# A change to a kernel

A Trainium2 kernel in raw Bass. Each change is traced through the code before it is run; then its result is given, and at the end why.

## The inputs

From the reference program:

~~~python
kernel_name = 'mk_gps_d2_gnn_r32_a1d1ba'
~~~

The reference program's inputs, by name, type and shape:

~~~text
x: float32 [3125, 256]
src: int32 [50000]
dst: int32 [50000]
edge_attr_3: float32 [50000, 3]
L0_gnn_W: float32 [256, 256]
L0_gnn_a_src: float32 [8, 32]
L0_gnn_a_dst: float32 [8, 32]
L0_gnn_edge_W: float32 [256, 3]
L0_gnn_edge_b: float32 [256]
L0_gnn_bias: float32 [256]
L0_mix_wq: float32 [256, 256]
L0_mix_wk: float32 [256, 256]
L0_mix_wv: float32 [256, 256]
L0_mix_wo: float32 [256, 256]
L0_mix_bo: float32 [256]
L0_mix_ln_k_g: float32 [64]
L0_mix_ln_k_b: float32 [64]
L0_mix_ln_v_g: float32 [64]
L0_mix_ln_v_b: float32 [64]
L0_ffn_gate_w: float32 [256, 8]
L0_ffn_gate_b: float32 [8]
L0_ffn_w1: float32 [8, 256, 1024]
L0_ffn_b1: float32 [8, 1024]
L0_ffn_w2: float32 [8, 1024, 256]
L0_ffn_b2: float32 [8, 256]
L1_gnn_W1: float32 [256, 512]
L1_gnn_att_src1: float32 [4, 128]
L1_gnn_att_dst1: float32 [4, 128]
L1_gnn_b1: float32 [512]
L1_gnn_W2: float32 [512, 256]
L1_gnn_att_src2: float32 [1, 256]
L1_gnn_att_dst2: float32 [1, 256]
L1_gnn_b2: float32 [256]
L1_mix_W_qkv: float32 [256, 384]
L1_mix_W_out: float32 [128, 256]
L1_mix_b_out: float32 [256]
L1_ffn_router_w: float32 [32, 256]
L1_ffn_router_b: float32 [32]
L1_ffn_W1: float32 [32, 256, 64]
L1_ffn_b1: float32 [32, 64]
L1_ffn_W2: float32 [32, 64, 256]
L1_ffn_b2: float32 [32, 256]
~~~

## The kernel

This version passes the check below. Parts that the changes do not touch are left out, as marked.

~~~python
from contextlib import ExitStack
import concourse.bass as bass
from concourse import mybir
F32 = mybir.dt.float32
BF16 = mybir.dt.bfloat16
I32 = mybir.dt.int32
ALU = mybir.AluOpType
ACT = mybir.ActivationFunctionType
AX = mybir.AxisListType.X
P = 128
N = 3125
D = 256
E = 50000
NT = -(-N // P)
# ... lines 15 to 17 left out
EB = 256
NB = -(-E // EB)
W = NB + NT - 1
SUB = EB // P
WS = W * SUB
# ... lines 23 to 28 left out
MH, MD = 4, 64
E0, F0 = 8, 1024
CAP = -(-5 * N // (4 * E0))
H1, DH1 = 4, 128
E1, F1 = 32, 64
LH, LD = 4, 32
T1 = (NPAD - E1) // P + E1
ENC_ROWS = 3 * (3 * 3 + 1)
# ... lines 37 to 42 stand in the diff
    def sbuf(self, name, shape, dt=F32):
        return self.stack.enter_context(self.nc.sbuf_tensor(name, shape, dt))
    def dram(self, name, shape, dt=F32):
        return self.nc.dram_tensor(name, shape, dt, kind="Internal").ap()
class Stage:
    def __init__(self, prog, name):
        self.prog, self.nc, self.name = prog, prog.nc, name
# ... lines 50 to 52 left out
    def sem(self, name):
        s = self.nc.alloc_semaphore(f"{self.name}_{name}")
        self.sems.append(s)
        return s
    def sem_sw(self, name):
        return self.nc.alloc_semaphore(f"{self.name}_{name}")
    def sbuf(self, name, shape, dt=F32):
        return self.stack.enter_context(self.nc.sbuf_tensor(f"{self.name}_{name}", shape, dt))
    def psum(self, name, shape, dt=F32):
        return self.stack.enter_context(self.nc.psum_tensor(f"{self.name}_{name}", shape, dt))
# ... lines 63 to 73 left out
        self.prog.used = self.sems
        return False
def split3(step, out, value, rest):
    dve = step.engine
    step(dve.tensor_copy(out[0], value))
    step(dve.tensor_tensor(rest[0], value, out[0], ALU.subtract))
    step(dve.tensor_copy(out[1], rest[0]))
    step(dve.tensor_tensor(rest[1], rest[0], out[1], ALU.subtract))
    step(dve.tensor_copy(out[2], rest[1]))
class Steps:
    def __init__(self, engine, sem):
        self.engine, self.sem, self.n = engine, sem, 0
# ... lines 86 to 89 left out
def edge_items(prog, K, x, dst):
    with Stage(prog, "items") as st:
# ... lines 92 to 97 left out
        count = st.sbuf("count", [P, NT - 1])
# ... lines 99 to 127 left out
        first = carve(8)
# ... lines 129 to 136 left out
        s_ident = st.sem("ident")
# ... lines 138 to 141 left out
        s_count = st.sem("count")
        s_total = st.sem("total")
        s_gather = st.sem_sw("gather")
        s_rows = st.sem("rows")
# ... lines 146 to 149 left out
        s_turn = st.sem("turn")
        s_turned = st.sem("turned")
        s_srcf = st.sem("srcf")
        s_zero = st.sem("zero")
# ... lines 154 to 156 left out
        block = st.block()
# ... lines 158 to 186 left out
        def _(act):
            act.wait_ge(s_parts, 6)
            for k in range(ENC_ROWS // 3):
                act.dma_start(K.attr_parts[k].rearrange("(c p e) -> p c e", c=WC, p=WP), attr_parts[:, :, k, :]).then_inc(s_stored, 16)
            act.wait_ge(s_stored, 16 * (ENC_ROWS // 3))
# ... lines 192 to 216 left out
            def step(ins):
                n[0] += 1
                ins.then_inc(s_dve, 1)
                dve.wait_ge(s_dve, n[0])
# ... lines 221 to 293 left out
        total, gap, within = (st.sbuf(n, [P, NT]) for n in ("total", "gap", "within"))
# ... lines 295 to 297 left out
        ps = st.psum("ps", [P, U, 4, P])
        s_stats, s_mom, s_std, s_rstd = st.sem("stats"), st.sem("mom"), st.sem("std"), st.sem("rstd")
        s_xn, s_turn, s_free = st.sem("xn"), st.sem("turn"), st.sem("free")
        block = st.block()
        @block.gpsimd
        def _(pool):
            st.clear_stale(pool)
# ... lines 305 to 338 left out
        def _(pe):
            for t in range(NT):
                pe.wait_ge(s_xn, t + 1)
                if t >= U:
                    pe.wait_ge(s_free, t - U + 1)
                pe.transpose(ps[:, t % U, 0, :], K.xn[:, t, 0:P], K.ident[:, :])
                pe.transpose(ps[:, t % U, 1, :], K.xn[:, t, P:D], K.ident[:, :]).then_inc(s_turn, 1)
# ... lines 346 to 351 left out
        after = K.xn[:, 2:4, :].rearrange("p t d -> p (t d)")[:, 0:L].bitcast(I32)
# ... lines 353 to 362 left out
        hot = st.sbuf("hot", [P, P])
        count = st.sbuf("count", [P, P])
# ... lines 365 to 373 left out
        ps_n = st.psum("ps_n", [P, P])
        s_in, s_copy, s_dve, s_fall, s_sum, s_flag, s_tri = (st.sem(n) for n in ("in", "copy", "dve", "fall", "sum", "flag", "tri"))
        s_read, s_sent, s_load, s_store = (st.sem_sw(n) for n in ("read", "sent", "load", "store"))
        s_hot, s_mm, s_used, s_rank, s_step, s_split = (st.sem(n) for n in ("hot", "mm", "used", "rank", "step", "split"))
        block = st.block()
# ... lines 379 to 499 left out
def project_l0(prog, K, A):
    R = DH0 + 1
# ... lines 502 to 530 left out
        block = st.block()
# ... lines 532 to 621 left out
            def step(ins):
                n[0] += 1
                ins.then_inc(s_dve, 1)
                dve.wait_ge(s_dve, n[0])
# ... lines 626 to 652 left out
def edge_scores_l0(prog, K, A):
    H, C = H0, C0
    with Stage(prog, "score0") as st:
        G, Q, U2 = 2, 5, 2
        GS = G * SUB
        R = ENC_ROWS
        al = K.al[:, 0:WS * H].rearrange("p (s h) -> p s h", h=H)
        near = K.arena_a[:, 0:NT * 3 * (D + H) // 2].bitcast(BF16).rearrange("p (t c d) -> p t c d", t=NT, c=3)
        flat = K.xn[:, :, :].rearrange("p t d -> p (t d)")
        al2 = flat[:, 0:WS * H].rearrange("p (s h) -> p s h", h=H)
        enc = flat[:, WS * H:WS * H + U2 * SUB * D].rearrange("p (u n) -> p u n", u=U2)
        prod = flat[:, WS * H + U2 * SUB * D:WS * H + 2 * U2 * SUB * D].rearrange("p (u n) -> p u n", u=U2)
        rel = st.sbuf("rel", [P, Q, G * EB], BF16)
        hot = st.sbuf("hot", [P, Q, G * EB], BF16)
# ... lines 667 to 672 left out
        rows = K.arena_b[:, 0:Q * GS * (ROW0 + H)].rearrange("p (q k r) -> p q k r", q=Q, k=GS)
        idx = st.sbuf("idx", [P, Q, GS], I32)
        rest = st.sbuf("rest", [P, 2, NT, H])
# ... lines 676 to 678 left out
        s_gath, gathered = K.gath, list(K.gathered)
        s_hot, s_al, s_fin, s_idx, s_terms, s_encw, s_en, s_hd, s_enc, s_prod, s_red = (
            st.sem(n) for n in ("hot", "al", "fin", "idx", "terms", "encw", "en", "hd", "enc", "prod", "red"))
# ... lines 682 to 686 left out
        turns = W // (G * Q)
        block = st.block()
# ... lines 689 to 756 left out
        def _(act):
            def sources(i, q):
                g = i * Q + q
                act.wait_ge(s_al, G * g + G)
                act.activation(idx[:, q, :], K.src_col[:, bass.ds(g * GS, GS)], ACT.Copy).then_inc(s_idx, 1)
# ... lines 762 to 794 left out
        def _(dve):
# ... lines 796 to 821 left out
            dve.sem_inc(s_hot, Q)
            dve.sem_inc(s_al, G * Q)
            dve.sem_inc(s_prod, U2)
            dve.sem_inc(s_red, U2)
# ... lines 826 to 846 left out
            turn(turns - 1, tail=True)
            dve.wait_ge(s_al, W + G * Q)
            dve.wait_ge(s_red, W + U2)
            dve.tensor_tensor(al[:, :, :], al[:, :, :], al2[:, :, :], ALU.add).then_inc(s_fin, 1)
            dve.wait_ge(s_fin, 1)
            turned = flat[:, 0:WS * H].rearrange("p (j c h) -> p j c h", c=C, h=H)
            view = al.rearrange("p (c j) h -> p j c h", c=C)
            for c in range(C):
# ... lines 855 to 883 stand in the diff
            with sp.Fori(0, turns) as i:
                for q in range(Q):
                    g = i * Q + q
                    sp.wait_ge(s_hot, g + 1)
# ... lines 888 to 931 stand in the diff
            def one_hot(i, q):
                g = i * Q + q
                dve.wait_ge(s_load[q], 16 * (i + 1))
# ... lines 935 to 993 stand in the diff
    with Stage(prog, name) as st:
        al = K.al[:, 0:WS * H].rearrange("p (s h) -> p s h", h=H)
        turn = K.xn[:, :, :].rearrange("p t d -> p (t d)")[:, 0:WS * H]
        pen_p = K.arena_a[0:R, 0:L]
        pen_n = K.arena_a[0:R, L:2 * L]
# ... lines 999 to 1002 left out
        ends_row = st.sbuf("ends_row", [1, 2, 2, C, H])
        carry_row = st.sbuf("carry_row", [1, 2, C + 2, H])
        carry = st.sbuf("carry", [R, 2])
        ps_in = st.psum("ps_in", [P, 2, 512])
        ps_row = st.psum("ps_row", [P, 2, 512])
# ... lines 1008 to 1022 stand in the diff
                if g >= 2:
                    pe.wait_ge(s_score, g - 1)
                for j in range(G):
                    ins = pe.transpose(ps_in[0:R, g % 2, j * P:(j + 1) * P],
                                       turn[:, (g * G + j) * R:(g * G + j + 1) * R], K.ident[:, :])
                ins.then_inc(s_turn, 1)
            for d in range(2):
                pe.wait_ge(s_end, d + 1)
                pe.transpose(ps_row[0:1, 0, 0:R], ends[:, d, 0:1], K.ident[0:R, 0:R])
                pe.transpose(ps_row[0:1, 0, R:2 * R], ends[:, d, 1:2], K.ident[0:R, 0:R]).then_inc(s_endrow, 1)
                pe.wait_ge(s_carry, d + 1)
                first = 0 if d == 0 else 2
                pe.transpose(ps_row[0:R, 1, 0:1], carry_row[:, d, first:first + C, :].rearrange("p c h -> p (c h)"),
                             K.ident[0:1, 0:1]).then_inc(s_carried, 1)
# ... lines 1037 to 1055 left out
        def _(act):
            for g in range(turns):
                act.wait_ge(s_turn, g + 1)
                act.activation(score[:, g * G * P:(g + 1) * G * P], ps_in[0:R, g % 2, 0:G * P], ACT.Copy).then_inc(s_score, 1)
            act.wait_ge(s_diff, 1)
            act.activation(score[:, :], score[:, :], ACT.Exp).then_inc(s_exp, 1)
            def put(out, b):
                act.activation(out, ps_in[:, b % 2, 0:G * R].rearrange("p (j c h) -> p c j h", j=G, h=H), ACT.Copy).then_inc(s_out, 1)
# ... lines 1064 to 1066 left out
            if keep_max is not None:
                kept = keep_max.rearrange("p (c j) h -> p c j h", j=J)
# ... lines 1069 to 1071 left out
                act.activation(keep_max[:, :, H], K.last_col[:, :], ACT.Copy).then_inc(s_out, 1)
                act.wait_ge(s_out, 2 * turns + 1)
        @block.vector
        def _(dve):
            n = [0]
            def step(ins):
                n[0] += 1
                ins.then_inc(s_step, 1)
                dve.wait_ge(s_step, n[0])
# ... lines 1081 to 1100 left out
            dve.tensor_tensor(score[:, :], score[:, :], back, ALU.subtract).then_inc(s_diff, 1)
            if keep_max is not None:
                dve.wait_ge(s_diff, 1)
                dve.tensor_scalar(pen_n, pen_n, -1.0 / BIG, None, ALU.mult).then_inc(s_diff, 1)
# ... lines 1105 to 1227 stand in the diff
    with Stage(prog, "sum0") as st:
        Q, U2 = 5, 4
        J = Q * U2
        AHEAD = 2
        al = K.al[:, 0:WS * H].rearrange("p (s h) -> p s h", h=H)
        rows = st.sbuf("rows", [P, Q, SUB, ROW0])
        hot = st.sbuf("hot", [P, Q, SUB, P])
        rel = st.sbuf("rel", [P, Q, SUB])
        ps = st.psum("ps", [P, U2, 512])
        zeros = st.sbuf("zeros", [P, 4 * D])
        blanks = blank.shape[0] // (4 * P)
        s_zeros, s_blank, s_zero = (st.sem(n) for n in ("zeros", "blank", "zero"))
        s_rows = [st.sem(f"rows{q}") for q in range(Q)]
        s_rel, s_hot, s_msg, s_sum, s_acc = (st.sem(n) for n in ("rel", "hot", "msg", "sum", "acc"))
        turns = W // J
        block = st.block()
        @block.sync
        def _(sp):
            with sp.Fori(0, turns) as i:
                for j in range(J):
                    w, q = i * J + j, j % Q
                    sp.wait_ge(s_sum, w + 1)
                    sp.dma_start(rows[:, q, :, :], K.edge_h0[bass.ds(w * EB, EB), :].rearrange("(s p) r -> p s r", p=P)).then_inc(s_rows[q], 16)
        @block.scalar
        def _(act):
# ... lines 1253 to 1255 left out
            with act.Fori(0, turns) as i:
                for j in range(J):
                    w, q = i * J + j, j % Q
                    act.wait_ge(s_sum, w + 1)
                    act.activation(rel[:, q, :], K.rel_col[:, bass.ds(w * SUB, SUB)], ACT.Copy).then_inc(s_rel, 1)
# ... lines 1261 to 1285 left out
        def _(dve):
            def message(i, j):
                w, q = i * J + j, j % Q
                dve.wait_ge(s_rows[q], 16 * (i * (J // Q) + j // Q + 1))
                view = rows[:, q, :, :].rearrange("p s (h r) -> p (s h) r", h=H)
                dve.tensor_tensor(view, view, al[:, bass.ds(w * SUB, SUB), :].rearrange("p s h -> p (s h)").unsqueeze(2).broadcast_to([P, SUB * H, R]),
                                  ALU.mult).then_inc(s_msg, 1)
            def add(i, j):
                w, u = i * J + j, j % U2
                window = dve.value_load(K.window[0:1, bass.ds(w, 1)], min_val=0, max_val=NT - 1)
                dve.wait_ge(s_sum, w + 1 + Q)
                dve.wait_ge(s_acc, w + U2)
                dve.tensor_tensor(acc[:, window, :], acc[:, window, :], ps[:, u, 0:ROW0], ALU.add).then_inc(s_acc, 1)
# ... lines 1299 to 1313 left out
def finish_l0(prog, K, A):
    R = DH0 + 1
    with Stage(prog, "fin0") as st:
# ... lines 1317 to 1319 left out
        ps = st.psum("ps", [P, 4, 512])
        s_b, s_dve, s_mm, s_add = (st.sem(n) for n in ("b", "dve", "mm", "add"))
        acc = K.acc0[:, :, :].rearrange("p t (h r) -> p t h r", r=R)
        block = st.block()
        @block.sync
        def _(sp):
            load_rows(sp, s_b, bias[:, 0, :], A["g0_b"])
            load_rows(sp, s_b, bias[:, 1, :], A["m0_bo"])
        @block.gpsimd
        def _(pool):
            st.clear_stale(pool)
        @block.tensor
        def _(pe):
            for t in range(NT):
                if t >= 4:
                    pe.wait_ge(s_add, t - 3)
                for k in range(2):
                    ins = pe.matmul(ps[:, t % 4, 0:D], lhsT=K.xn_t[:, k, t * P:(t + 1) * P], rhs=K.mix[:, k, :], start=(k == 0), stop=(k == 1))
                ins.then_inc(s_mm, 1)
# ... lines 1339 to 1341 left out
            def step(ins):
                n[0] += 1
                ins.then_inc(s_dve, 1)
                dve.wait_ge(s_dve, n[0])
# ... lines 1346 to 1358 left out
    shape = [P, NT, EX]
# ... lines 1360 to 1382 left out
        logits, tmp, hot, before, placed = (st.sbuf(n, [P, NT, E0]) for n in ("logits", "tmp", "hot", "before", "placed"))
        total, upto = st.sbuf("total", [P, NT, E0]), st.sbuf("upto", [P, NT, E0])
        best, pick, esum, prob, place, kept, slot, far, away = (
            st.sbuf(n, [P, NT]) for n in ("best", "pick", "esum", "prob", "place", "kept", "slot", "far", "away"))
        ps_l = st.psum("ps_l", [P, 512])
        ps_c = st.psum("ps_c", [P, 2, 512])
        s_w, s_const, s_logits, s_dve, s_hot, s_count = (st.sem(n) for n in ("w", "const", "logits", "dve", "hot", "count"))
        s_diff, s_exp, s_slot = (st.sem(n) for n in ("diff", "exp", "slot"))
        s_sent = st.sem_sw("sent")
        s_first = st.sem("first")
        block = st.block()
        @block.sync
        def _(sp):
            sp.dma_start(gw[:, :, :], A["f0_gw"].rearrange("(k p) n -> p k n", p=P)).then_inc(s_w, 16)
            load_rows(sp, s_w, gb[:, :], A["f0_gb"])
            for e in range(2):
                load_expert_l0(sp, A, *expert_weights_l0(K), e, e, s_first)
            sp.wait_ge(s_first, 64)
# ... lines 1401 to 1427 left out
        def _(act):
            act.wait_ge(s_diff, 1)
            act.activation(tmp[:, :, :], tmp[:, :, :], ACT.Exp).then_inc(s_exp, 1)
# ... lines 1431 to 1433 left out
            def step(ins):
                n[0] += 1
                ins.then_inc(s_dve, 1)
                dve.wait_ge(s_dve, n[0])
# ... lines 1438 to 1466 left out
def experts_l0(prog, K, A):
    FC = F0 // P
# ... lines 1469 to 1473 left out
        at = 4 * F0 + 2 * FC * D
        rows = [a[:, at + e * M * D:at + (e + 1) * M * D].rearrange("p (m d) -> p m d", m=M) for e in range(2)]
# ... lines 1476 to 1480 left out
        ps_t = st.psum("ps_t", [P, 2, 512])
# ... lines 1482 to 1487 left out
        block = st.block()
# ... lines 1489 to 1569 left out
        block = st.block()
        @block.gpsimd
        def _(pool):
            st.clear_stale(pool)
            for t in range(NT):
                pool.indirect_dma_start(y[:, t, :], None, K.y_slots, bass.IndirectOffsetOnAxis(ap=K.slot_from[:, t:t + 1], axis=0)).then_inc(s_y[t // U], 16)
# ... lines 1576 to 1578 left out
            def step(ins):
                n[0] += 1
                ins.then_inc(s_dve, 1)
                dve.wait_ge(s_dve, n[0])
# ... lines 1583 to 1593 left out
def project_l1(prog, K, A):
    R = DH1 + 1
# ... lines 1596 to 1605 left out
        block = st.block()
# ... lines 1607 to 1619 left out
        def _(pool):
            st.clear_stale(pool)
            pool.memset(row.rearrange("p u (h r) -> p (u h) r", r=R)[:, :, DH1:R], 1.0).then_inc(s_one, 1)
# ... lines 1623 to 1657 left out
def linear_attention_l1(prog, K, A):
    KD = LH * LD
    with Stage(prog, "mix1") as st:
# ... lines 1661 to 1667 left out
        G = -(-N // 512)
# ... lines 1669 to 1681 left out
        block = st.block()
        @block.sync
        def _(sp):
            sp.dma_start(w[:, :, :], A["m1_wkv"].rearrange("(k p) n -> p k n", p=P)).then_inc(s_w, 16)
            sp.dma_start(wqt[:, :], A["m1_wqt"]).then_inc(s_w, 16)
            sp.dma_start(wo[:, :], A["m1_wo"]).then_inc(s_w, 16)
        @block.gpsimd
        def _(pool):
            st.clear_stale(pool)
# ... lines 1691 to 1765 left out
    shape = [P, NT, H]
# ... lines 1767 to 1783 left out
def middle_l1(prog, K, A):
    R = DH1 + 1
    HW = H1 * DH1
    with Stage(prog, "mid1") as st:
        acc = K.acc1
# ... lines 1789 to 1806 left out
        block = st.block()
# ... lines 1808 to 1885 left out
            def step(ins):
                n[0] += 1
                ins.then_inc(s_dve, 1)
                dve.wait_ge(s_dve, n[0])
# ... lines 1890 to 1912 left out
        acc = K.acc2
# ... lines 1914 to 1916 left out
        ps = st.psum("ps", [P, 4, 512])
        s_b, s_dve, s_f, s_exp, s_mm, s_add = (st.sem(n) for n in ("b", "dve", "f", "exp", "mm", "add"))
        block = st.block()
        @block.sync
        def _(sp):
            load_rows(sp, s_b, bias[:, 0, :], A["g1_b2"])
            load_rows(sp, s_b, bias[:, 1, :], A["m1_bo"])
        @block.gpsimd
        def _(pool):
            st.clear_stale(pool)
        @block.tensor
        def _(pe):
            for t in range(NT):
                if t >= 4:
                    pe.wait_ge(s_add, t - 3)
                for k in range(2):
                    ins = pe.matmul(ps[:, t % 4, 0:D], lhsT=K.xn_t[:, k, t * P:(t + 1) * P], rhs=K.mix[:, k, :], start=(k == 0), stop=(k == 1))
                ins.then_inc(s_mm, 1)
        @block.scalar
        def _(act):
            act.wait_ge(s_f, 1)
            act.activation(f1, f1, ACT.Exp).then_inc(s_exp, 1)
            act.activation(f2, f2, ACT.Exp).then_inc(s_exp, 1)
# ... lines 1940 to 1942 left out
            def step(ins):
                n[0] += 1
                ins.then_inc(s_dve, 1)
                dve.wait_ge(s_dve, n[0])
# ... lines 1947 to 1962 left out
def route_l1(prog, K, A):
    with Stage(prog, "route1") as st:
        shape = [P, NT, E1]
        WIDE = NT * E1
# ... lines 1967 to 1972 left out
        logits, tmp, hot, total = (K.al[:, k * WIDE:(k + 1) * WIDE].rearrange("p (t e) -> p t e", e=E1) for k in range(4))
        upto, before, placed = (K.arena_b[:, k * WIDE:(k + 1) * WIDE].rearrange("p (t e) -> p t e", e=E1) for k in range(3))
        passed = K.arena_b[:, 3 * WIDE:3 * WIDE + T1 * E1].rearrange("p (j e) -> p j e", e=E1)
        best, pick, slot = (st.sbuf(n, [P, NT]) for n in ("best", "pick", "slot"))
        tiles_i, tiles_s = st.sbuf("tiles_i", [P, E1], I32), st.sbuf("tiles_s", [P, E1], I32)
        filled, tiles, ends, first = (st.sbuf(n, [P, E1]) for n in ("filled", "tiles", "ends", "first"))
# ... lines 1979 to 1981 left out
        s_w, s_const, s_logits, s_dve, s_hot, s_count, s_slot = (st.sem(n) for n in ("w", "const", "logits", "dve", "hot", "count", "slot"))
        s_sent = st.sem_sw("sent")
        halves = ((0, 512), (512, WIDE))
        block = st.block()
        @block.sync
        def _(sp):
            sp.dma_start(rw[:, :, :], A["f1_rwt"].rearrange("(k p) n -> p k n", p=P)).then_inc(s_w, 16)
            load_rows(sp, s_w, rb[:, :], A["f1_rb"])
# ... lines 1990 to 2051 left out
def experts_l1(prog, K, A):
    with Stage(prog, "moe1") as st:
        Q, U2 = 4, 2
        sizes = {"rows": D, "w": 2 * F1 + D, "xs_t": 2 * P, "h_t": P, "y": D}
        at, tile = 0, {}
# ... lines 2057 to 2059 left out
        rows, w, xs_t, h_t, y = tile.values()
        w1, w2 = w[:, :, 0:2 * F1], w[:, :, 2 * F1:]
        b1 = st.sbuf("b1", [F1, E1])
        ps_t, ps_h, ps_y = (st.psum(n, [P, U2, 512]) for n in ("ps_t", "ps_h", "ps_y"))
# ... lines 2064 to 2066 left out
        turns = T1 // Q
        block = st.block()
# ... lines 2069 to 2143 left out
        def _(dve):
            def turned(i, q):
# ... lines 2146 to 2186 left out
def combine_l1(prog, K, out):
    with Stage(prog, "join1") as st:
        y = K.xn
        s_y = [st.sem_sw(f"y{c}") for c in range(NT // U)]
        s_sum, s_out = st.sem("sum"), st.sem("out")
        block = st.block()
        @block.gpsimd
        def _(pool):
            st.clear_stale(pool)
            for t in range(NT):
                pool.indirect_dma_start(y[:, t, :], None, K.y_slots1, bass.IndirectOffsetOnAxis(ap=K.slot_to[:, t:t + 1], axis=0)).then_inc(s_y[t // U], 16)
        @block.vector
        def _(dve):
            for c in range(NT // U):
                dve.wait_ge(s_y[c], 16 * U)
                part = y[:, c * U:(c + 1) * U, :]
                dve.tensor_tensor(part, part, K.x[:, c * U:(c + 1) * U, :], ALU.add).then_inc(s_sum, 1)
        @block.sync
        def _(sp):
            for c in range(NT // U):
                sp.wait_ge(s_sum, c + 1)
# ... lines 2208 to 2211 left out
def stages(prog, K, A, out):
# ... lines 2213 to 2217 left out
    segment_softmax(prog, K, "soft0", H0, C0)
# ... lines 2219 to 2221 left out
    route_l0(prog, K, A)
    experts_l0(prog, K, A)
    combine_l0(prog, K)
# ... lines 2225 to 2236 stand in the diff
    layer_norm(prog, K, "ln3")
    route_l1(prog, K, A)
    experts_l1(prog, K, A)
# ... lines 2240 to 2242 left out
def build(nc, A, out):
    with ExitStack() as stack:
        prog = Program(nc, stack)
        K = Keep()
        K.x = prog.sbuf("x", [P, NT, D])
        K.xn = prog.sbuf("xn", [P, NT, D])
        K.xn_t = prog.sbuf("xn_t", [P, 2, NPAD])
        K.ident = prog.sbuf("ident", [P, P])
        K.iota_row = prog.sbuf("iota_row", [P, P])
        K.iota_part = prog.sbuf("iota_part", [P, 1])
        K.eps = prog.sbuf("eps", [P, 1])
        K.src_col = prog.sbuf("src_col", [P, WS], I32)
        K.rel_col = prog.sbuf("rel_col", [P, WS])
        K.last_col = prog.sbuf("last_col", [P, WS])
        K.hi_col = prog.sbuf("hi_col", [P, WS], BF16)
        K.window = prog.sbuf("window", [P, W], I32)
        K.src_s = prog.dram("src_s", [NB, EB], I32)
        K.dst_s = prog.dram("dst_s", [NB, EB], I32)
        K.attr_s = prog.dram("attr_s", [3 * NB, EB])
        K.pair_a, K.pair_b = (prog.dram(f"pair_{n}", [NB * EB, 2], I32) for n in "ab")
        K.attr_a, K.attr_b = (prog.dram(f"attr_{n}", [NB * EB, 3]) for n in "ab")
# ... lines 2264 to 2274 left out
        K.arena_a = prog.sbuf("arena_a", [P, NT * 526])
        K.arena_b = prog.sbuf("arena_b", [P, NT * H0 * (DH0 + 1)])
        K.tab0 = K.arena_b[:, :].rearrange("p (t r) -> p t r", t=NT)
        K.acc0 = K.arena_a[:, 0:NT * H0 * (DH0 + 1)].rearrange("p (t r) -> p t r", t=NT)
        K.al = prog.sbuf("al", [P, WS * (2 * H1 + 1)])
        K.slot_to = prog.sbuf("slot_to", [P, NT], I32)
        K.slot_from = prog.sbuf("slot_from", [P, NT], I32)
        K.gate = prog.sbuf("gate", [P, NT])
# ... lines 2283 to 2296 stand in the diff
    import concourse.bacc as _bacc
    from concourse import mybir as _mybir
    from concourse.bass_utils import run_bass_kernel_spmd as _run
    a = {k: _np.asarray(v) for k, v in inputs.items()}
    slots = NB * EB
    def padded(v, fill):
        return _np.concatenate([v, _np.full((slots - E,) + v.shape[1:], fill, v.dtype)])
# ... lines 2304 to 2341 left out
~~~

## The check

Each version is built for the chip and then run in the instruction-level simulator with its race detector on. The run must end, and the outputs must be finite and agree with the reference within bounds. A version can fail by a data race, a semaphore race, a deadlock, NaN or inf, wrong values, a read of memory that it has not written, or a refusal by the build. The simulator fills memory that was never written with NaN and refuses most reads of bytes that still belong to an earlier tile.

## Change 1, to the kernel above

~~~diff
--- before.py
+++ after.py
@@ -37,6 +37,10 @@
 SPLITS0 = 2 * 5 + 7
 C0, C1, C2 = 11, 22, 110
 ROW0 = H0 * (DH0 + 1)
+STAGED = list(range(3, W, 4))
+EARLY = {H1: 55, 1: 48}
+KQ = 5
+HELD_AT = 2 * (WS // C1) * P
 class Program:
     def __init__(self, nc, stack):
         self.nc, self.stack, self.used = nc, stack, []
@@ -855,29 +859,58 @@
                 ins = dve.scalar_tensor_tensor(turned[:, :, c, :], view[:, :, c, :], NEG_SLOPE, view[:, :, c, :], ALU.mult, ALU.max)
             ins.then_inc(s_fin, 1)
             dve.wait_ge(s_fin, 2)
-        K.gathered = [n + 16 * GS * turns for n in K.gathered]
-def edge_scores_l1(prog, K, name, H, C):
+        for q in range(Q):
+            K.gathered[q] += 16 * GS * turns
+def gather_rows(pool, K, table, rows, windows, s_free):
+    Q = rows.shape[1]
+    for n, w in enumerate(windows):
+        q = n % Q
+        if n >= Q:
+            pool.wait_ge(s_free[q], 16 * (n // Q))
+        for s in range(SUB):
+            pool.indirect_dma_start(rows[:, q, s, :], None, table,
+                                    bass.IndirectOffsetOnAxis(ap=K.src_col[:, w * SUB + s:w * SUB + s + 1], axis=0)).then_inc(K.gath[q], 16)
+def store_rows(queue, K, kept, first, rows, count, s_free):
+    Q = rows.shape[1]
+    for n in range(count):
+        q = n % Q
+        queue.wait_ge(K.gath[q], K.gathered[q] + 16 * SUB * (n // Q + 1))
+        queue.dma_start(kept[(first + n) * EB:(first + n + 1) * EB, :].rearrange("(s p) r -> p s r", p=P),
+                        rows[:, q, :, :]).then_inc(s_free[q], 16)
+    for q in range(Q):
+        queue.wait_ge(s_free[q], 16 * len(range(q, count, Q)))
+def count_gathered(K, n, Q):
+    for q in range(Q):
+        K.gathered[q] += 16 * SUB * len(range(q, n, Q))
+def edge_scores_l1(prog, K, name, H, C, RW, table, kept):
     with Stage(prog, name) as st:
         G, Q = 2, 5
         GS = G * SUB
+        T3 = NT + 3
         al = K.al[:, 0:WS * H].rearrange("p (s h) -> p s h", h=H)
+        flat = K.xn[:, :, :].rearrange("p t d -> p (t d)")
         rows = st.sbuf("rows", [P, Q, G * 2 * EB], BF16)
         hot = st.sbuf("hot", [P, Q, G, 2, EB], BF16)
-        pick = st.sbuf("pick", [P, Q, GS, NT], BF16)
-        free = K.xn[:, :, :].rearrange("p t d -> p (t d)")[:, WS * H1:]
-        prod = free[:, 0:Q * GS * H * NT].rearrange("p (q k n) -> p q k n", q=Q, k=GS)
-        red = st.sbuf("red", [P, Q, GS * H])
+        pick = st.sbuf("pick", [P, Q, GS, T3], BF16)
+        at = WS * H1
+        prod = flat[:, at:at + Q * GS * H * T3].rearrange("p (q k n) -> p q k n", q=Q, k=GS)
+        at += Q * GS * H1 * T3
+        near = flat[:, at:at + W * H * 3 // 2].bitcast(BF16).rearrange("p (w h c) -> p w h c", h=H, c=3)
         src_terms = st.sbuf("src_terms", [P, 3, H, NT], BF16)
-        dst_terms = st.sbuf("dst_terms", [P, NT, 3, H], BF16)
-        near = st.sbuf("near", [P, Q, G, 3, H], BF16)
+        dst_t = st.sbuf("dst_t", [NT, H, P])
+        is_window = st.sbuf("is_window", [NT, W])
         rest = st.sbuf("rest", [P, 2, H, NT])
+        near_rest = K.arena_a[:, 0:2 * H * W].rearrange("p (r h w) -> p r h w", r=2, h=H)
+        held = K.arena_a[:, HELD_AT:HELD_AT + KQ * SUB * RW].rearrange("p (q s r) -> p q s r", q=KQ, s=SUB)
         ps = st.psum("ps", [P, Q, 512])
-        first = GS * H * NT
+        ps_t = st.psum("ps_t", [P, 512])
+        ps_n = st.psum("ps_n", [P, 2, 512])
         s_load = [st.sem(f"load{q}") for q in range(Q)]
-        s_near0, s_near1 = st.sem("near0"), st.sem("near1")
-        s_terms, s_hot, s_pick, s_mm, s_prod, s_red, s_al, s_fin = (
-            st.sem(n) for n in ("terms", "hot", "pick", "mm", "prod", "red", "al", "fin"))
+        s_free = [st.sem(f"free{q}") for q in range(KQ)]
+        s_terms, s_turn, s_near, s_hot, s_pick, s_mm, s_prod, s_red, s_fin = (
+            st.sem(n) for n in ("terms", "turn", "near", "hot", "pick", "mm", "prod", "red", "fin"))
         turns = W // (G * Q)
+        early = EARLY[H]
         block = st.block()
         @block.sync
         def _(sp):
@@ -888,44 +921,35 @@
                     sp.dma_start(rows[:, q, :], K.edge_rows[bass.ds(g, 1), :].partition_broadcast(P).rearrange("p a e -> p (a e)")).then_inc(s_load[q], 16)
         @block.scalar
         def _(act):
-            act.wait_ge(s_terms, 10)
-            with act.Fori(0, turns) as i:
-                for q in range(Q):
-                    g = i * Q + q
-                    window = act.value_load(K.window[0:1, bass.ds(g * G, 1)], min_val=0, max_val=NT - 1)
-                    act.wait_ge(s_mm, g + 1)
-                    act.activation(near[:, q, 0, :, :], dst_terms[:, window, :, :], ACT.Copy).then_inc(s_near0, 1)
+            store_rows(act, K, kept, 0, held, early, s_free)
         @block.gpsimd
         def _(pool):
             st.clear_stale(pool)
-            pool.wait_ge(s_terms, 10)
-            with pool.Fori(0, turns) as i:
-                for q in range(Q):
-                    g = i * Q + q
-                    window = pool.value_load(K.window[0:1, bass.ds(g * G + 1, 1)], min_val=0, max_val=NT - 1)
-                    pool.wait_ge(s_mm, g + 1)
-                    pool.nop(nofuse=True)
-                    pool.tensor_copy(near[:, q, 1, :, :], dst_terms[:, window, :, :]).then_inc(s_near1, 1)
+            gather_rows(pool, K, table, held, STAGED[0:early], s_free)
         @block.tensor
         def _(pe):
-            pe.sem_inc(s_mm, Q)
-            pe.wait_ge(s_terms, 10)
+            for h in range(H):
+                ins = pe.transpose(ps_t[0:NT, h * P:(h + 1) * P], K.att_n[:, :, H + h], K.ident[:, :])
+            ins.then_inc(s_turn, 1)
+            pe.wait_ge(s_terms, 2)
+            for h in range(H):
+                ins = pe.matmul(ps_n[:, h // 2, (h % 2) * W:(h % 2 + 1) * W], lhsT=dst_t[:, h, :], rhs=is_window[:, :], start=True, stop=True)
+            ins.then_inc(s_near, 1)
+            pe.wait_ge(s_terms, 12)
             with pe.Fori(0, turns) as i:
                 for q in range(Q):
                     g = i * Q + q
                     pe.wait_ge(s_hot, g + 1 + Q)
-                    pe.wait_ge(s_al, g + 1)
-                    pe.wait_ge(s_near0, g + 1)
-                    pe.wait_ge(s_near1, g + 1)
+                    pe.wait_ge(s_prod, g + 1)
                     for m in range(G):
                         for s in range(SUB):
                             k = m * SUB + s
+                            at_k = ps[:, q, k * H * T3:(k + 1) * H * T3].rearrange("p (h t) -> p h t", t=T3)
                             for c in range(3):
-                                pe.matmul(ps[:, q, k * H * NT:(k + 1) * H * NT], lhsT=hot[:, q, m, 1, s * P:(s + 1) * P],
-                                          rhs=src_terms[:, c, :, :].rearrange("p h t -> p (h t)"), start=(c == 0), stop=(c == 2))
-                            for c in range(3):
-                                ins = pe.matmul(ps[:, q, first + k * H:first + (k + 1) * H], lhsT=hot[:, q, m, 0, s * P:(s + 1) * P],
-                                                rhs=near[:, q, m, c, :], start=(c == 0), stop=(c == 2))
+                                pe.matmul(at_k[:, :, 0:NT], lhsT=hot[:, q, m, 1, s * P:(s + 1) * P],
+                                          rhs=src_terms[:, c, :, :], start=(c == 0), stop=(c == 2))
+                            ins = pe.matmul(at_k[:, :, NT:T3], lhsT=hot[:, q, m, 0, s * P:(s + 1) * P],
+                                            rhs=near[:, g * G + m, :, :], start=True, stop=True)
                     ins.then_inc(s_mm, 1)
         @block.vector
         def _(dve):
@@ -935,59 +959,59 @@
                 dve.wait_ge(s_mm, g + 1)
                 dve.tensor_scalar(hot[:, q, :, :, :].rearrange("p m a e -> p (m a e)"), rows[:, q, :], K.iota_part[:, 0:1], None, ALU.is_equal).then_inc(s_hot, 1)
                 dve.wait_ge(s_prod, g + 1)
-                dve.tensor_tensor(pick[:, q, :, :], K.iota_row[:, 0:NT].unsqueeze(1).broadcast_to([P, GS, NT]),
+                dve.tensor_tensor(pick[:, q, :, 0:NT], K.iota_row[:, 0:NT].unsqueeze(1).broadcast_to([P, GS, NT]),
                                   K.hi_col[:, bass.ds(g * GS, GS)].unsqueeze(2).broadcast_to([P, GS, NT]), ALU.is_equal).then_inc(s_pick, 1)
             def mask(i, q):
                 g = i * Q + q
-                dve.wait_ge(s_pick, g + 1)
+                dve.wait_ge(s_pick, g + 2)
                 dve.wait_ge(s_mm, g + 1 + Q)
                 dve.wait_ge(s_red, g + 1)
-                dve.tensor_tensor(prod[:, q, :, :].rearrange("p k (h t) -> p k h t", t=NT), ps[:, q, 0:first].rearrange("p (k h t) -> p k h t", k=GS, t=NT),
-                                  pick[:, q, :, :].unsqueeze(2).broadcast_to([P, GS, H, NT]), ALU.mult).then_inc(s_prod, 1)
-            def pick_source(i, q):
+                dve.tensor_tensor(prod[:, q, :, :].rearrange("p k (h t) -> p k h t", t=T3), ps[:, q, 0:GS * H * T3].rearrange("p (k h t) -> p k h t", k=GS, t=T3),
+                                  pick[:, q, :, :].unsqueeze(2).broadcast_to([P, GS, H, T3]), ALU.mult).then_inc(s_prod, 1)
+            def total(i, q):
                 g = i * Q + q
                 dve.wait_ge(s_prod, g + 1 + Q)
-                dve.wait_ge(s_al, g + 1)
-                dve.tensor_reduce(red[:, q, :], prod[:, q, :, :].rearrange("p k (h t) -> p (k h) t", t=NT), AX, ALU.add).then_inc(s_red, 1)
-            def add_target(i, q):
-                g = i * Q + q
-                dve.wait_ge(s_red, g + 1 + Q)
-                dve.tensor_tensor(al[:, bass.ds(g * GS, GS), :].rearrange("p k h -> p (k h)") if H == 1 else al[:, bass.ds(g * GS, GS), :],
-                                  red[:, q, :] if H == 1 else red[:, q, :].rearrange("p (k h) -> p k h", h=H),
-                                  ps[:, q, first:first + GS * H] if H == 1 else ps[:, q, first:first + GS * H].rearrange("p (k h) -> p k h", h=H), ALU.add).then_inc(s_al, 1)
-            def turn(i, head=False, tail=False):
+                dve.tensor_reduce(al[:, bass.ds(g * GS, GS), :].rearrange("p k h -> p (k h)") if H == 1 else al[:, bass.ds(g * GS, GS), :],
+                                  prod[:, q, :, :].rearrange("p k (h t) -> p (k h) t", t=T3) if H == 1 else prod[:, q, :, :].rearrange("p k (h t) -> p k h t", t=T3),
+                                  AX, ALU.add).then_inc(s_red, 1)
+            def turn(i, tail=False):
                 for q in range(Q):
                     mask(i, q)
-                    if q:
-                        add_target(i, q - 1)
-                    elif not head:
-                        add_target(i - 1, Q - 1)
-                    pick_source(i, q)
                     if q + 2 < Q:
                         one_hot(i, q + 2)
                     elif not tail:
                         one_hot(i + 1, q + 2 - Q)
+                    total(i, q)
             step = Steps(dve, s_terms)
+            dve.wait_ge(s_turn, 1)
+            step(dve.tensor_copy(dst_t[:, :, :].rearrange("t h p -> t (h p)"), ps_t[0:NT, 0:H * P]))
+            step(dve.tensor_scalar(is_window[:, :], K.window[0:NT, :], K.iota_part[0:NT, 0:1], None, ALU.is_equal))
             split3(step, [src_terms[:, c, :, :] for c in range(3)], K.att_n[:, :, 0:H].rearrange("p t h -> p h t"), [rest[:, r, :, :] for r in range(2)])
-            by_tile = [rest[:, r, :, :].rearrange("p h t -> p (h t)").rearrange("p (t h) -> p t h", h=H) for r in range(2)]
-            split3(step, [dst_terms[:, :, c, :] for c in range(3)], K.att_n[:, :, H:2 * H], by_tile)
-            for s in (s_hot, s_prod, s_red, s_al):
+            dve.wait_ge(s_near, 1)
+            if H == 1:
+                split3(step, [near[:, :, 0, c] for c in range(3)], ps_n[:, 0, 0:W], [near_rest[:, r, 0, :] for r in range(2)])
+            else:
+                split3(step, [near[:, :, :, c].rearrange("p w (b a) -> p b a w", a=2) for c in range(3)],
+                       ps_n[:, :, 0:2 * W].rearrange("p b (a w) -> p b a w", a=2),
+                       [near_rest[:, r, :, :].rearrange("p (b a) w -> p b a w", a=2) for r in range(2)])
+            dve.memset(pick[:, :, :, NT:T3], 1.0).then_inc(s_pick, 1)
+            dve.wait_ge(s_pick, 1)
+            for s in (s_hot, s_prod, s_red):
                 dve.sem_inc(s, Q)
             one_hot(0, 0)
             one_hot(0, 1)
-            turn(0, head=True)
-            with dve.Fori(0, turns - 2) as i:
-                turn(i + 1)
+            with dve.Fori(0, turns - 1) as i:
+                turn(i)
             turn(turns - 1, tail=True)
-            add_target(turns - 1, Q - 1)
-            dve.wait_ge(s_al, W // G + Q)
-            turned = K.xn[:, :, :].rearrange("p t d -> p (t d)")[:, 0:WS * H].rearrange("p (j c h) -> p j c h", c=C, h=H)
+            dve.wait_ge(s_red, W // G + Q)
+            turned = flat[:, 0:WS * H].rearrange("p (j c h) -> p j c h", c=C, h=H)
             view = al.rearrange("p (c j) h -> p j c h", c=C)
             for c in range(C):
                 ins = dve.scalar_tensor_tensor(turned[:, :, c, :], view[:, :, c, :], NEG_SLOPE, view[:, :, c, :], ALU.mult, ALU.max)
             ins.then_inc(s_fin, 1)
             dve.wait_ge(s_fin, 1)
-def segment_softmax(prog, K, name, H, C, keep_max=None):
+        count_gathered(K, early, KQ)
+def segment_softmax(prog, K, name, H, C, keep_max=None, RW=0, table=None, kept=None):
     J = WS // C
     R, L = C * H, J * P
     G = min(4, 512 // P)
@@ -1008,15 +1032,23 @@
         s_pen, s_turn, s_score, s_step, s_end, s_endrow = (st.sem(n) for n in ("pen", "turn", "score", "step", "end", "endrow"))
         s_carry, s_carried, s_diff, s_exp, s_back, s_out = (st.sem(n) for n in ("carry", "carried", "diff", "exp", "back", "out"))
         turns = J // G
+        s_free = [st.sem(f"free{q}") for q in range(KQ)]
+        early, late = (EARLY[H], len(STAGED) - EARLY[H]) if table is not None else (0, 0)
+        if late:
+            held = K.arena_a[:, HELD_AT:HELD_AT + KQ * SUB * RW].rearrange("p (q s r) -> p q s r", q=KQ, s=SUB)
         block = st.block()
         @block.sync
         def _(sp):
             for pen, rows in ((pen_p, K.pen_prev), (pen_n, K.pen_next)):
                 sp.dma_start(pen,
                              bass.AP(tensor=rows.tensor, offset=0, ap=[[L, C], [0, H], [1, L]])).then_inc(s_pen, 16)
+            if late:
+                store_rows(sp, K, kept, early, held, late, s_free)
         @block.gpsimd
         def _(pool):
             st.clear_stale(pool)
+            if late:
+                gather_rows(pool, K, table, held, STAGED[early:], s_free)
         @block.tensor
         def _(pe):
             for g in range(turns):
@@ -1105,123 +1137,102 @@
                 dve.wait_ge(s_diff, 2)
                 dve.tensor_tensor(run[:, :], back, pen_n, ALU.mult).then_inc(s_diff, 1)
                 dve.wait_ge(s_diff, 3)
-def aggregate(prog, K, name, H, RW, table, acc, extra=None):
-    X = 0 if extra is None else extra.shape[2]
+        count_gathered(K, late, KQ)
+def aggregate(prog, K, name, H, RW, table, kept, acc, extra):
+    X = extra.shape[2]
     B = 1 if RW <= 512 else 2
     part = -(-(RW + X) // B)
     with Stage(prog, name) as st:
-        Q, U2 = 5, 4
-        J = Q * U2
+        U2, QH = 4, 4
+        QS, QD = (1, 5) if B > 1 else (2, 8)
+        HALF = 1 if B > 1 else SUB
         al = K.al[:, 0:WS * H].rearrange("p (s h) -> p s h", h=H)
-        rows = st.sbuf("rows", [P, Q, SUB, B * part])
-        hot = st.sbuf("hot", [P, Q, SUB, P])
-        idx = st.sbuf("idx", [P, Q, SUB], I32)
-        s_idx = st.sem("idx")
-        HALF = 1 if B > 1 else SUB
-        weight = st.sbuf("weight", [P, Q, H])
-        s_extra, s_pad = st.sem("extra"), st.sem("pad")
-        s_weight, s_msg2 = st.sem("weight"), st.sem("msg2")
+        rows = K.xn[:, :, :].rearrange("p t d -> p (t d)")[:, 0:(QD + QS) * SUB * B * part].rearrange(
+            "p (q s r) -> p q s r", q=QD + QS, s=SUB)
+        hot = st.sbuf("hot", [P, QH, SUB, P])
         ps = st.psum("ps", [P, U2, B, 512])
         s_gath, gathered = K.gath, list(K.gathered)
-        s_hot, s_msg, s_sum, s_acc, s_zero = (st.sem(n) for n in ("hot", "msg", "sum", "acc", "zero"))
+        s_rows = [st.sem(f"rows{q}") for q in range(QS)]
+        s_ready, s_act, s_sum, s_acc, s_pad = (st.sem(n) for n in ("ready", "act", "sum", "acc", "pad"))
+        direct = [w for w in range(W) if w not in STAGED]
+        slot, landed = {}, {}
+        for n, w in enumerate(direct):
+            slot[w] = n % QD
+            landed[w] = (s_gath[n % QD], gathered[n % QD] + 16 * SUB * (n // QD + 1))
+        for n, w in enumerate(STAGED):
+            slot[w] = QD + n % QS
+            landed[w] = (s_rows[n % QS], 16 * (n // QS + 1))
+        per_act = 1 if HALF == SUB else 2
         block = st.block()
+        @block.sync
+        def _(sp):
+            for n, w in enumerate(STAGED):
+                if n >= QS:
+                    sp.wait_ge(s_sum, STAGED[n - QS] + 1)
+                sp.dma_start(rows[:, slot[w], :, 0:RW], kept[n * EB:(n + 1) * EB, :].rearrange("(s p) r -> p s r", p=P)).then_inc(s_rows[n % QS], 16)
         @block.gpsimd
         def _(pool):
             st.clear_stale(pool)
             if B * part > RW + X:
                 pool.memset(rows[:, :, :, RW + X:], 0.0).then_inc(s_pad, 1)
-            with pool.Fori(0, W // J) as i:
-                for j in range(J):
-                    w, q = i * J + j, j % Q
-                    pool.wait_ge(s_idx, w + 1)
-                    pool.nop(nofuse=True)
-                    for s in range(SUB):
-                        pool.indirect_dma_start(rows[:, q, s, 0:RW], None, table,
-                                                bass.IndirectOffsetOnAxis(ap=idx[:, q, s:s + 1], axis=0)).then_inc(s_gath[q], 16)
+            for n, w in enumerate(direct):
+                if n >= QD:
+                    pool.wait_ge(s_sum, direct[n - QD] + 1)
+                for s in range(SUB):
+                    pool.indirect_dma_start(rows[:, slot[w], s, 0:RW], None, table,
+                                            bass.IndirectOffsetOnAxis(ap=K.src_col[:, w * SUB + s:w * SUB + s + 1], axis=0)).then_inc(s_gath[n % QD], 16)
         @block.scalar
         def _(act):
-            def sources(i, j):
-                w, q = i * J + j, j % Q
-                act.wait_ge(s_sum, w + 1)
-                act.activation(idx[:, q, :], K.src_col[:, bass.ds(w * SUB, SUB)], ACT.Copy).then_inc(s_idx, 1)
-                if X:
-                    act.activation(rows[:, q, :, RW:RW + X], extra[:, bass.ds(w * SUB, SUB), :], ACT.Copy).then_inc(s_extra, 1)
+            for w in range(W):
+                act.wait_ge(*landed[w])
+                act.activation(rows[:, slot[w], :, RW:RW + X], extra[:, w * SUB:(w + 1) * SUB, :], ACT.Copy).then_inc(s_act, 1)
                 if HALF < SUB:
-                    act.activation(weight[:, q, :], al[:, bass.ds(w * SUB + 1, 1), :].rearrange("p s h -> p (s h)"), ACT.Copy).then_inc(s_weight, 1)
-            def message(i, j):
-                if HALF < SUB:
-                    w, q = i * J + j, j % Q
-                    act.wait_ge(s_gath[q], gathered[q] + 32 * (i * (J // Q) + j // Q + 1))
-                    act.wait_ge(s_weight, w + 1)
                     for h in range(H):
-                        part = rows[:, q, 1, h * (RW // H):(h + 1) * (RW // H)]
-                        ins = act.activation(part, part, ACT.Copy, scale=weight[:, q, h:h + 1])
-                    ins.then_inc(s_msg2, 1)
-            ahead = Q - 2
-            for j in range(ahead):
-                sources(0, j)
-            with act.Fori(0, W // J - 1) as i:
-                for j in range(J):
-                    sources(i + (j + ahead) // J, (j + ahead) % J)
-                    message(i, j)
-            for j in range(J):
-                if j + ahead < J:
-                    sources(W // J - 1, j + ahead)
-                message(W // J - 1, j)
+                        cols = rows[:, slot[w], 1, h * (RW // H):(h + 1) * (RW // H)]
+                        ins = act.activation(cols, cols, ACT.Copy, scale=al[:, w * SUB + 1, h:h + 1])
+                    ins.then_inc(s_act, 1)
         @block.tensor
         def _(pe):
-            pe.sem_inc(s_sum, Q)
             if B * part > RW + X:
                 pe.wait_ge(s_pad, 1)
-            with pe.Fori(0, W // J) as i:
-                for j in range(J):
-                    w, q, u = i * J + j, j % Q, j % U2
-                    pe.wait_ge(s_hot, w + 1)
-                    pe.wait_ge(s_msg, w + 1)
-                    if HALF < SUB:
-                        pe.wait_ge(s_msg2, w + 1)
-                    if X:
-                        pe.wait_ge(s_extra, w + 1)
-                    pe.wait_ge(s_acc, w + 1)
-                    for s in range(SUB):
-                        for b in range(B):
-                            ins = pe.matmul(ps[:, u, b, 0:part], lhsT=hot[:, q, s, :], rhs=rows[:, q, s, b * part:(b + 1) * part],
-                                            start=(s == 0), stop=(s == SUB - 1))
-                    ins.then_inc(s_sum, 1)
+            for w in range(W):
+                u = w % U2
+                pe.wait_ge(s_ready, 2 * (w + 1))
+                pe.wait_ge(s_act, per_act * (w + 1))
+                if w >= U2:
+                    pe.wait_ge(s_acc, w - U2 + 2)
+                for s in range(SUB):
+                    for b in range(B):
+                        ins = pe.matmul(ps[:, u, b, 0:part], lhsT=hot[:, w % QH, s, :], rhs=rows[:, slot[w], s, b * part:(b + 1) * part],
+                                        start=(s == 0), stop=(s == SUB - 1))
+                ins.then_inc(s_sum, 1)
         @block.vector
         def _(dve):
-            def message(i, j):
-                w, q = i * J + j, j % Q
+            def message(w):
+                if w >= QH:
+                    dve.wait_ge(s_sum, w - QH + 1)
+                dve.tensor_tensor(hot[:, w % QH, :, :], K.iota_row[:, :].unsqueeze(1).broadcast_to([P, SUB, P]),
+                                  K.rel_col[:, w * SUB:(w + 1) * SUB].unsqueeze(2).broadcast_to([P, SUB, P]), ALU.is_equal).then_inc(s_ready, 1)
+                dve.wait_ge(*landed[w])
+                view = rows[:, slot[w], 0:HALF, 0:RW].rearrange("p s (h r) -> p (s h) r", h=H)
+                dve.tensor_tensor(view, view, al[:, w * SUB:w * SUB + HALF, :].rearrange("p s h -> p (s h)").unsqueeze(2).broadcast_to([P, HALF * H, RW // H]),
+                                  ALU.mult).then_inc(s_ready, 1)
+            def add(w):
+                window = dve.value_load(K.window[0:1, w:w + 1], min_val=0, max_val=NT - 1)
                 dve.wait_ge(s_sum, w + 1)
-                for s in range(SUB):
-                    ins = dve.tensor_scalar(hot[:, q, s, :], K.iota_row[:, :], K.rel_col[:, bass.ds(w * SUB + s, 1)], None, ALU.is_equal)
-                ins.then_inc(s_hot, 1)
-                dve.wait_ge(s_gath[q], gathered[q] + 32 * (i * (J // Q) + j // Q + 1))
-                view = rows[:, q, 0:HALF, 0:RW].rearrange("p s (h r) -> p (s h) r", h=H)
-                dve.tensor_tensor(view, view, al[:, bass.ds(w * SUB, HALF), :].rearrange("p s h -> p (s h)").unsqueeze(2).broadcast_to([P, HALF * H, RW // H]),
-                                  ALU.mult).then_inc(s_msg, 1)
-            def add(i, j):
-                w, u = i * J + j, j % U2
-                window = dve.value_load(K.window[0:1, bass.ds(w, 1)], min_val=0, max_val=NT - 1)
-                dve.wait_ge(s_sum, w + 1 + Q)
-                dve.wait_ge(s_acc, w + U2)
+                dve.wait_ge(s_acc, w + 1)
                 out = acc[:, window, :].rearrange("p (b c) -> p b c", b=B)
-                dve.tensor_tensor(out, out, ps[:, u, :, 0:part], ALU.add).then_inc(s_acc, 1)
-            dve.sem_inc(s_acc, U2)
-            dve.memset(acc, 0.0).then_inc(s_zero, 1)
-            dve.wait_ge(s_zero, 1)
-            message(0, 0)
-            message(0, 1)
-            with dve.Fori(0, W // J - 1) as i:
-                for j in range(J):
-                    message(i + (j + 2) // J, (j + 2) % J)
-                    add(i, j)
-            for j in range(J):
-                if j + 2 < J:
-                    message(W // J - 1, j + 2)
-                add(W // J - 1, j)
-            dve.wait_ge(s_acc, W + U2)
-        K.gathered = [n + 32 * (W // Q) for n in K.gathered]
+                dve.tensor_tensor(out, out, ps[:, w % U2, :, 0:part], ALU.add).then_inc(s_acc, 1)
+            dve.memset(acc, 0.0).then_inc(s_acc, 1)
+            message(0)
+            message(1)
+            for w in range(W):
+                if w + 2 < W:
+                    message(w + 2)
+                add(w)
+            dve.wait_ge(s_acc, W + 1)
+        for n in range(QD):
+            K.gathered[n] += 16 * SUB * len(range(n, len(direct), QD))
 def aggregate_l0(prog, K):
     H, acc, blank = H0, K.acc0, K.slots1
     R = DH0 + 1
@@ -2225,12 +2236,12 @@
     layer_norm(prog, K, "ln2")
     linear_attention_l1(prog, K, A)
     project_l1(prog, K, A)
-    for H, C, RW, table, acc in ((H1, C1, H1 * (DH1 + 1), K.table1, K.acc1),
-                                 (1, C2, D + 1, K.table2, K.acc2)):
+    for H, C, RW, table, kept, acc in ((H1, C1, H1 * (DH1 + 1), K.table1, K.kept1, K.acc1),
+                                       (1, C2, D + 1, K.table2, K.kept2, K.acc2)):
         keep = K.al[:, WS * H:WS * (2 * H + 1)].rearrange("p (s h) -> p s h", h=H + 1)
-        edge_scores_l1(prog, K, f"score_h{H}", H, C)
-        segment_softmax(prog, K, f"soft_h{H}", H, C, keep)
-        aggregate(prog, K, f"sum_h{H}", H, RW, table, acc, keep)
+        edge_scores_l1(prog, K, f"score_h{H}", H, C, RW, table, kept)
+        segment_softmax(prog, K, f"soft_h{H}", H, C, keep, RW, table, kept)
+        aggregate(prog, K, f"sum_h{H}", H, RW, table, kept, acc, keep)
         if H == H1:
             middle_l1(prog, K, A)
     finish_l1(prog, K, A)
@@ -2283,14 +2294,16 @@
         K.y_slots = prog.dram("y_slots", [E0 * CAP, D])
         K.table1 = prog.dram("table1", [NPAD, H1 * (DH1 + 1)])
         K.table2 = prog.dram("table2", [NPAD, D + 1])
+        K.kept1 = prog.dram("kept1", [len(STAGED) * EB, H1 * (DH1 + 1)])
+        K.kept2 = prog.dram("kept2", [len(STAGED) * EB, D + 1])
         width = H1 * (DH1 + 1) + H1 + 1
         K.acc1 = K.arena_a[:, 0:NT * (width + width % 2)].rearrange("p (t c) -> p t c", t=NT)
         K.acc2 = K.arena_a[:, 0:NT * (D + 3)].rearrange("p (t c) -> p t c", t=NT)
         K.tab2 = K.arena_b[:, 0:NT * (D + 1)].rearrange("p (t c) -> p t c", t=NT)
         K.att_n = prog.sbuf("att_n", [P, NT, 2 * H0])
         K.mix = prog.sbuf("mix", [P, 2, D])
-        K.gath = [nc.alloc_semaphore(f"gath{q}") for q in range(5)]
-        K.gathered = [0] * 5
+        K.gath = [nc.alloc_semaphore(f"gath{q}") for q in range(8)]
+        K.gathered = [0] * 8
         stages(prog, K, A, out)
 def kernel(**inputs):
     import numpy as _np
~~~

### Trace

1. Hunks in order.
   - Constants: `STAGED`, `EARLY`, `KQ`, `HELD_AT`.
   - `edge_scores_l0`: `K.gathered` is now bumped in place for q < 5.
   - New helpers `gather_rows`, `store_rows` and `count_gathered` use `K.gath`, `s_free` and `kept`.
   - `edge_scores_l1`: `prod` and `near` in `K.xn`; `near_rest` and `held` in `arena_a`; new `dst_t`, `is_window`, `ps_t`, `ps_n`. `s_al`, `s_near0` and `s_near1` are gone, and `add_target` is folded into `total`. The act, pool, PE and DVE programs are rewritten.
   - `segment_softmax`: late gathers on pool and stores on sync.
   - `aggregate`: unrolled, with rows in `K.xn`, slots split into direct and staged, and semaphores `s_ready`, `s_act`, `s_rows`.
   - `stages` and `build`: new arguments, `kept1`, `kept2`, and eight `gath` semaphores.

2. Sizes. NT = 25, NB = 196, W = 220, WS = 440. `STAGED` is 3, 7, ..., 219, which is 55 windows. `HELD_AT` = 2·20·128 = 5120. `held` for H = 4 is 5·2·516 = 5160 floats, ending at 10280, inside `arena_a`'s 25·526 = 13150. `near_rest` ends at 1760. The two share no bytes.

3. `K.xn` holds 6400 floats. `at` starts at 1760, `prod` takes 5·4·4·28 = 2240 and ends at 4000, and `near` takes 220·4·3/2 = 1320 and ends at 5320. The bitcast gives 2640 bf16, equal to 220·4·3. For H = 1 it gives 660, equal to 220·3. Both views fit.

4. PSUM in the score stage: `ps` 5 banks, `ps_t` 1, `ps_n` 2, so 8. One slot of `ps` uses 4·4·28 = 448 of 512 columns, and `ps_n` uses 440 per bank. Does the extra `start=True` break a sum? The PSUM page of the Trainium skill says a first matmul clears the bits of the whole bank and not the data. Here the three-term source group for k is complete before the `near` matmul starts, and that group is a single matmul. No open group is cleared.

5. Staging loop. For n = 0..4 the pool gathers without a wait. At n = 5 it waits `s_free[0]` ≥ 16, which is the completion of store 0. At n = 54, q = 4, it waits 160, ten stores. The store waits `K.gath[q]` ≥ base + 32·(n//5 + 1), and both gathers of that slot must be complete to reach it, since the next pair is issued only after the store. For H = 1 the split is 48 early and 7 late, and `first = early` keeps `kept` in the order in which `aggregate` reads it. The shared semaphore count is sound, on the reading that the engine functions are traced where they are decorated.

6. Prologue of `edge_scores_l1`. PE transposes and gives `s_turn` 1. DVE takes steps 1 and 2, and PE at `pe.wait_ge(s_terms, 2)` forms `ps_n` and gives `s_near` 1. DVE reaches 7 after the first `split3`, waits `s_near`, and ends at 12. PE's `pe.wait_ge(s_terms, 12)` is met. `is_window` reads `K.window[0:NT, :]`. The printed code otherwise reads only row 0, and the writer is left out, so whether rows 1 to 24 are filled cannot be told here.

7. Credits before the main loop. DVE does the pick memset, so `s_pick` = 1, which agrees with `dve.wait_ge(s_pick, g + 2)`. Then `for s in (s_hot, s_prod, s_red): dve.sem_inc(s, Q)` gives each 5. What of `s_mm`? The old PE program began with `pe.sem_inc(s_mm, Q)`. The diff removes that line together with `pe.wait_ge(s_terms, 10)`, and the added PE lines hold no `sem_inc`. The DVE tuple does not name `s_mm` either. The act program is now only `store_rows`, and pool's is `clear_stale` and `gather_rows`.

8. Do the waits still expect the credit? `one_hot` keeps `dve.wait_ge(s_mm, g + 1)`, and `mask` keeps `dve.wait_ge(s_mm, g + 1 + Q)`. First trip: `one_hot(0, 0)` has g = 0. It waits `s_load[0]` ≥ 16, met because sync's `sp.wait_ge(s_hot, g + 1)` passes on the credit of 5. Then it waits `s_mm` ≥ 1, with `s_mm` = 0.

9. Can PE raise it? The only remaining increment is `ins.then_inc(s_mm, 1)` at the end of PE's trip. For g = 0 that trip first needs `pe.wait_ge(s_hot, g + 1 + Q)`, which is `s_hot` ≥ 6. `s_hot` is 5, and the sixth comes from the one-hot instruction of `one_hot(0, 0)`, which stands behind the `s_mm` wait. DVE waits on PE and PE waits on DVE.

10. Might an unprinted line hold an increment? Lines 884 to 887 are the four printed sync lines, 888 to 931 are in the diff, 932 to 934 are the three printed lines of `one_hot`, and 935 onwards is in the diff. The stage's engine programs are visible in full, so none is hidden there. The cycle is closed, and every schedule meets it in `score_h4`.

11. Remaining places, `aggregate`. Rows take 6·2·522 = 6264 floats for H = 4 and 10·2·259 = 5180 for H = 1, both within 6400. Window 0 needs `s_ready` ≥ 2 and `s_act` ≥ 2 (1 for H = 1). `add(0)` waits `s_acc` ≥ 1, given by the memset. PE at w = 4 waits `s_acc` ≥ 2, which is the memset and `add(0)`. Direct slot reuse waits `s_sum` of the direct window eight or five places back in `direct`. These counts agree.

12. `segment_softmax`: for H = 1, L = 512, so the pens end at 1024, below `held` at 5120. For H = 4 they end exactly at 5120 and `late` = 0. For layer 0 `table` is None, so nothing is gathered. Lines 999 to 1002 are left out, so other uses of `arena_a` there are unseen.

13. Weighing. No operand in the printed lines is plainly illegal, so the build probably completes. The unseen writer of `K.window` is only a possible fault. The missing `s_mm` credit is certain, stopping DVE at its first one-hot and PE at its first trip of `score_h4`. The forecast is a deadlock.

Verdict before the run: it deadlocks (chance of passing: 3 in 100).

### Result

The version deadlocked.

~~~text
DeadlockException: Deadlock detected!
simulate(): machine quiescent with 7 timeline(s) still parked — deadlock:
  Core 0: DVE waits for PE, PE waits for DVE.
  The program has branches, so an instruction said to be still to come may never run.
  Core 0: DVE is stuck at I-8707 (TensorScalarPtr, kernel.py:960): score_h4_mm (Sem177) is 0 and must be >= 1. PE I-8501 (Matmult, kernel.py:951) would add 1, but comes 18 instructions after I-8464, where PE is stuck; 4 more instructions would add to it.
  Core 0: PE is stuck at I-8464 (RegisterAlu, just before kernel.py:949): score_h4_hot (Sem175) is 5 and must be >= 6. DVE I-8707 (TensorScalarPtr, kernel.py:960) would add 1, but DVE is stuck at it; 9 more instructions would add to it.
  Core 0: PL is stuck at I-8960 (EventSemaphore, just before kernel.py:71): barrier_Pool_Activation_PE_DVE_SP_gather (Sem96) is 1 and must be >= 4. ACT I-9166 (Drain, just before kernel.py:1188) would add 1, but comes 20 instructions after I-8952, where ACT is stuck; 46 more instructions would add to it.
  Core 0: ACT is stuck at I-8952 (EventSemaphore, just before kernel.py:1091): barrier_Pool_Activation_PE_DVE_SP_release (Sem97) is 0 and must be >= 1. PL I-8961 (EventSemaphore, just before kernel.py:71) would add 4, but comes 1 instruction after I-8960, where PL is stuck; 11 more instructions would add to it.
  Core 0: SP is stuck at I-30150 (FusedRegOps, just before kernel.py:921): score_h4_hot (Sem175) is 5 and must be >= 6. DVE I-8707 (TensorScalarPtr, kernel.py:960) would add 1, but DVE is stuck at it; 9 more instructions would add 
~~~

## Trying a fix

Steps 7 to 9 found this: DVE's `score_h4_mm` 0 of 1 is `one_hot`'s wait, PE's `score_h4_hot` 5 of 6 its first trip. The repair restores the deleted `pe.sem_inc(s_mm, Q)` on PE, so `s_mm` keeps one incrementing engine. `aggregate` re-counted its dropped credits.

~~~diff
--- before.py
+++ after.py
@@ -929,4 +929,5 @@
         @block.tensor
         def _(pe):
+            pe.sem_inc(s_mm, Q)
             for h in range(H):
                 ins = pe.transpose(ps_t[0:NT, h * P:(h + 1) * P], K.att_n[:, :, H + h], K.ident[:, :])
~~~

With the credit of 5, `one_hot` of g passes once PE has ended trip g - 5, and `mask` waits for trip g itself, so both counts agree. The first run finished the prologue and the early staging of `score_h4`, which lowers the risk there. Still unrun are the main loop, the late staging and the unrolled `aggregate`, whose counts agree on paper; wrong values from the unseen rows of `K.window` remain possible. A pass is likely. Chance of passing: 80 in 100.

The patched version passed the check.

The run confirms that the credit cures the deadlock: the main loop, the late staging and the unrolled `aggregate` now run to the end with values inside the bounds; the patched version was not run on a chip. The credit stands ahead of PE's first transpose and adds no wait, so no overlap and no part of the change is given up. The printed code shows no other place to mend.

## Why change 1 failed

The deciding rule comes from the code: a wait that is still short of its count is met only by increments that can still run. Before the change PE gave `s_mm` its credit of 5 ahead of any wait, which met the `s_mm` wait of `one_hot` for the first five slots, so DVE could make `one_hot(0, 0)` and `one_hot(0, 1)` before any matmul. The change removed the credit and kept the wait. A chip would hang too, since the debugging page of the Trainium skill lists unsatisfiable semaphore waits as a cause of hangs.

The trace in hindsight. Steps 7 to 9 decided it, and they hold. Step 10 rightly ruled out an unprinted increment.

Step 6 left open who writes rows 1 to 24 of `K.window`. The patched version keeps that read and passes, so the check found no fault in it. The early staging loop of step 5 had already run to its end in `score_h4` in the first run, since the GpSimd engine and ACT stood at the end barrier. The H = 1 part of step 5, step 11 and the H = 1 and H = 4 parts of step 12 cover code beyond the stop; the patched version leaves that code as it is and passes. Step 12 left open other uses of `arena_a`, and the check found no fault there either.

To carry over. When an engine's program is rewritten around a loop whose slots start with credited semaphores, list every wait that counts on each credit and find either the surviving `sem_inc` for it or a count or guard rewritten to do without the credit, as in `aggregate`, above all when the credit stood on another engine than its waits.
